# A change to a kernel

A Trainium2 kernel in raw Bass. Each change is traced through the code before it is run; then its result is given, and at the end why.

## The inputs

From the reference program:

~~~python
kernel_name = 'mk_decoder_preln_d4_seqx_r8_a0a6e4'
~~~

The reference program's inputs, by name, type and shape:

~~~text
x: float32 [16, 128, 128]
ctx_1024: float32 [16, 128, 128]
fside_SxS2_0: float32 [128, 128]
L0_attn_W_attn: float32 [128, 384]
L0_attn_W_proj: float32 [128, 128]
L0_xattn_ifgate_w: float32 [16, 384]
L0_xattn_ifgate_b: float32 [16]
L0_xattn_outnorm_w: float32 [128]
L0_ffn_w_gate: float32 [128, 8]
L0_ffn_w_noise: float32 [128, 8]
L0_ffn_Wd: float32 [8, 128, 64]
L0_ffn_bd: float32 [8, 64]
L0_ffn_Wu: float32 [8, 64, 128]
L0_ffn_bu: float32 [8, 128]
L1_attn_rotation_params: float32 [16, 8]
L1_attn_entangle_params: float32 [16, 8]
L1_xattn_ln_g: float32 [128]
L1_xattn_ln_b: float32 [128]
L1_xattn_cln_g: float32 [128]
L1_xattn_cln_b: float32 [128]
L1_xattn_Wq: float32 [128, 1024]
L1_xattn_Wkv: float32 [128, 128]
L1_xattn_Wo: float32 [1024, 128]
L1_xattn_Wff1: float32 [128, 1024]
L1_xattn_Wff2: float32 [512, 128]
L1_ffn_W1: float32 [512, 128]
L1_ffn_b1: float32 [512]
L1_ffn_W2: float32 [128, 512]
L1_ffn_b2: float32 [128]
L1_ffn_scale: float32 []
L2_attn_W_in: float32 [128, 512]
L2_attn_conv_w: float32 [256, 1, 4]
L2_attn_conv_b: float32 [256]
L2_attn_W_x: float32 [256, 96]
L2_attn_W_dt: float32 [64, 256]
L2_attn_b_dt: float32 [256]
L2_attn_A_log: float32 [256, 16]
L2_attn_D_param: float32 [256]
L2_attn_W_out: float32 [256, 128]
L2_xattn_W_q: float32 [128, 1024]
L2_xattn_W_k: float32 [128, 1024]
L2_xattn_W_v: float32 [128, 1024]
L2_xattn_W_out: float32 [1024, 128]
L2_xattn_b_out: float32 [128]
L2_ffn_w_gate: float32 [352, 128]
L2_ffn_w_up: float32 [352, 128]
L2_ffn_w_down: float32 [128, 352]
L3_attn_Wq: float32 [128, 512]
L3_attn_bq: float32 [512]
L3_attn_Wk: float32 [128, 512]
L3_attn_bk: float32 [512]
L3_attn_Wv: float32 [128, 512]
L3_attn_bv: float32 [512]
L3_attn_Wo: float32 [512, 128]
L3_attn_bo: float32 [128]
L3_attn_alpha: float32 [8, 64]
L3_attn_aug_param: float32 [1, 8, 64]
L3_attn_ln_scale: float32 [128]
L3_attn_ln_bias: float32 [128]
L3_xattn_w: float32 [1, 1, 128]
L3_xattn_u: float32 [1, 1, 128]
L3_ffn_gate_w: float32 [14, 128]
L3_ffn_w1: float32 [14, 128, 256]
L3_ffn_b1: float32 [14, 256]
L3_ffn_w2: float32 [14, 256, 128]
L3_ffn_b2: float32 [14, 128]
~~~

## The kernel

This version passes the check below. Parts that the changes do not touch are left out, as marked.

~~~python
from contextlib import ExitStack
import numpy as np
import concourse.bass as bass
from concourse import mybir
from concourse.alu_op_type import AluOpType as ALU
F32 = mybir.dt.float32
BF16 = mybir.dt.bfloat16
U32 = mybir.dt.uint32
I32 = mybir.dt.int32
ACT = mybir.ActivationFunctionType
AX = mybir.AxisListType
P = 128
NB = 16
D = 128
QUAD = 4
NQ = NB // QUAD
TOK = NB * P
QT = QUAD * P
# ... lines 19 to 21 left out
LAYOUT = {
    "const": dict(ident=(128, 128), mask_qk=(128, 128), mask_kq=(128, 128), decay=(128, 128),
                  heads=(128, 16), heads16=(128, 8), sel_e=(24, 512), low=(128, 84), rows3=(128, 32), pair16=(128, 2)),
    "l0_attn": dict(wq=(128, 128), wk=(128, 128), wv=(128, 128), wo=(128, 128)),
    "l0_mlstm": dict(wg=(128, 48), bias=(128, 2), gain=(128, 128)),
    "l0_moe": dict(wg=(128, 8), wd=(128, 512), bd=(128, 4), wu=(128, 512), bu=(24, 128)),
# ... lines 28 to 34 left out
    "l2_ffn": dict(wg=(128, 384), wu=(128, 384), wd=(128, 352)),
# ... lines 36 to 71 left out
        self.nc, self.G, self.tag, self.stack, self.sems = nc, G, tag, ExitStack(), []
# ... lines 73 to 106 left out
def row_stats(nc, s, src, eps, twice=False):
    HALF = NB // 2
# ... lines 109 to 123 left out
        both, apart, spread, apart2 = (small[:, n, bs] for n in range(4))
# ... lines 125 to 151 left out
def variances(nc, dve, own, done, G, bs, eps, twice, link=None):
    st, both, apart, spread = (G.st[:, bs], *(G.spread[:, n, bs] for n in range(3)))
# ... lines 154 to 162 left out
    nc.vector.tensor_scalar(G.rs[:, bs], apart, 1.0 / D, eps, ALU.mult, ALU.add).then_inc(done, 1)
def scales(nc, pool, own, done, G, bs, eps, twice):
    rs, rs2, var, neg_half = G.rs[:, bs], G.rs2[:, bs], G.var[:, bs], G.neg_half[:, bs]
    power = nc.gpsimd.tensor_tensor(rs, rs, neg_half, ALU.pow)
    if not twice:
        power.then_inc(done, 1)
# ... lines 169 to 175 left out
    nc.gpsimd.tensor_tensor(rs, rs, rs2, ALU.mult).then_inc(done, 1)
# ... lines 177 to 182 left out
    def __init__(self, nc, G, s, first=NB - QUAD, twice=False, eps=1e-5):
        self.nc, self.G, self.first, self.twice, self.eps = nc, G, first, twice, eps
# ... lines 185 to 187 left out
        G.begun = self
# ... lines 189 to 210 left out
class Rest:
    def __init__(self, nc, G, s, begun):
        self.nc, self.G, self.first, self.applied, self.twice, self.eps = nc, G, begun.first, begun.applied, begun.twice, begun.eps
# ... lines 214 to 221 left out
    def share(self, b, me):
        return (b % QUAD == QUAD - 1) == bool(me)
    def early(self, eng, ops, me, q=None):
        for b in range(self.applied, self.first):
            if self.share(b, me) and q in (None, b // QUAD):
                normal(ops, self.G, b).then_inc(self.normed[me], 1)
    def late(self, eng, ops, me, q=None):
        eng.wait_ge(self.scaled, 1)
        for b in range(self.first, NB):
            if self.share(b, me) and q in (None, b // QUAD):
                normal(ops, self.G, b).then_inc(self.normed[me], 1)
    def wait_normed(self, pe, q):
        for me in range(2):
            after(pe, self.normed[me], sum(self.share(b, me) for b in range(self.applied, QUAD * (q + 1))))
class Lead:
    def __init__(self, nc, G, s, weights, banks, gT=None, bT=None):
        self.nc, self.G, self.weights, self.banks, self.gT, self.bT = nc, G, weights, banks, gT, bT
        self.spent, G.spent = G.spent, []
        for handle in G.cleared:
            nc.release_semaphore(handle)
        G.cleared = []
        begun, G.begun = G.begun, None
# ... lines 244 to 251 left out
        nc, G = self.nc, self.G
# ... lines 253 to 258 left out
    def scalar(self, act, q):
        nc, G = self.nc, self.G
        act.wait_ge(self.turned, q + 1)
        dst, bank = G.xnT[:, q * QUAD:(q + 1) * QUAD, :], heads4(G.ps[:, self.banks[q], :])
# ... lines 263 to 268 left out
def layernorm(nc, G, tag, weights, src=None, outT=None, eps=1e-5, gT=None, bT=None, also=None, also_act=None,
              also_pool=None, also_pe=None, fetch=None, more=(), twice=False):
    outT = G.xnT if outT is None else outT
    begun = None
    if src is None:
        src, begun, G.begun = (lambda b: G.x[:, b, :]), G.begun, None
    first, G.started = not G.started, True
    spent, G.spent = G.spent, []
    for handle in G.cleared:
        nc.release_semaphore(handle)
    G.cleared = []
# ... lines 280 to 365 left out
def wide_attention(nc, G, cfg, gT=None, bT=None):
    U, DV, HALF = 2, 64, 4
    STEPS = NB * U
# ... lines 369 to 372 left out
    with Scope(nc, G, cfg.tag) as s:
# ... lines 374 to 386 left out
        (b_made, b_set, x_ready, p_made, q_set, k_set, v_set, scored, bias_added, maxed, exped, inverted, normed, turned,
         copied, summed, o_copied, out_made, added) = (s.sem(n) for n in (
             "b_made", "b_set", "x_ready", "p_made", "q_set", "k_set", "v_set", "scored", "bias_added", "maxed", "exped",
# ... lines 390 to 392 left out
        engine = {name: eng for name, _, _, _, eng in cfg.proj}
# ... lines 394 to 399 left out
        def due(D, late):
            found = [(name, D // U + ahead_of) for name, parity, late_, ahead_of, _ in cfg.proj if (parity, late_) == (D % U, late)]
            return [(name, b) for name, b in found if b < NB] if D < STEPS else []
        def finished(D):
            b = (D - 4) // U
            return b if D >= 4 and D % U == 0 and b < NB else None
        order = [(name, 0) for name in first]
        for D in range(STEPS + 3):
# ... lines 408 to 415 left out
        def wait_taken(eng, m):
# ... lines 417 to 421 left out
            elif name == "kv":
# ... lines 423 to 429 left out
        def _(pe):
            def project(name, b):
# ... lines 432 to 438 left out
                elif name[0] == "v":
                    c0 = 512 * int(name[1])
                    mm = nc.tensor.matmul(bank, cfg.kvT[:, b, :], cfg.w["v"][:, c0:c0 + 512], start=True, stop=True)
                else:
                    tokens = G.xnT if name[0] == "q" else cfg.kvT
# ... lines 444 to 448 left out
            def scores(D):
                b, u = D // U, D % U
                pe.wait_ge(q_set, U * b + u + 1)
                pe.wait_ge(k_set, U * b + u + 1 if own else b + 1)
                if cfg.bias:
                    after(pe, bias_added, 2 * D)
                else:
                    after(pe, exped, 2 * (D - 1))
# ... lines 457 to 469 left out
            def times_v(D):
                b, u = D // U, D % U
                pe.wait_ge(copied, 2 * D + 2)
                pe.wait_ge(v_set, U * b + u + 1 if own else b + 1)
# ... lines 474 to 486 left out
            def finish(b):
                pe.wait_ge(o_copied, U * (b + 1))
# ... lines 489 to 501 left out
            for D in range(STEPS + 3):
# ... lines 503 to 508 left out
                if D < STEPS:
                    scores(D)
                if 2 <= D < STEPS + 2:
                    times_v(D - 2)
                if 1 <= D < STEPS + 1:
# ... lines 514 to 518 left out
                if 1 <= D < STEPS + 1:
# ... lines 520 to 524 left out
        def take(eng, me, name, b):
# ... lines 526 to 530 left out
            if name[0] in "qk":
                after(eng, scored, U * (b - 1))
            if name[0] == "v" or name == "kv":
                after(eng, summed, U * (b - VS + 1))
# ... lines 535 to 537 left out
            elif name[0] == "v":
                c0 = 512 * int(name[1])
                copy(v_sb[:, b % VS, c0:c0 + 512], bank).then_inc(v_set, 1)
            elif name[0] == "q":
# ... lines 542 to 547 left out
        def _(act):
            def take_o(D):
                b, u = D // U, D % U
# ... lines 551 to 553 left out
            def exponentials(D, n):
# ... lines 555 to 561 left out
                ins.then_inc(exped, 1)
# ... lines 563 to 570 left out
            for D in range(STEPS + 2):
                if own and 2 <= D:
                    take_o(D - 2)
                if D < STEPS:
# ... lines 575 to 582 left out
                if D < STEPS:
# ... lines 584 to 591 left out
        def _(dve):
            def maximum(D, n):
                if n == 0:
                    dve.wait_ge(scored, D + 1)
                after(dve, exped, 2 * (D - 2) + n + 1)
                values = S_of(D, n)
                if cfg.bias:
                    values = biased[:, D % 2, n, :]
                    nc.vector.tensor_tensor(values, S_of(D, n), cfg.bias(D % U, n), ALU.add).then_inc(bias_added, 1)
# ... lines 601 to 606 left out
            def invert(D, n):
                dve.wait_ge(exped, 2 * D + n + 1)
                after(dve, normed, 2 * (D - 2) + n + 1)
                nc.vector.reciprocal(recip[:, D % 2, n, :], row_sum[:, D % 2, n, :]).then_inc(inverted, 1)
            def add(b):
                dve.wait_ge(out_made, b + 1)
                if cfg.b_out is not None and b % QUAD == 0:
                    dve.wait_ge(x_ready, b // QUAD + 1)
                nc.vector.tensor_tensor(G.x[:, b, :], G.x[:, b, :], ring("out", b)[:, 0:P], ALU.add).then_inc(added, 1)
                if ahead:
                    dve.wait_ge(added, b + 1)
                    ahead.stats(b)
# ... lines 619 to 626 left out
            for D in range(STEPS + 3):
                if D < U and cfg.bias_ready:
                    cfg.bias_ready(dve, D)
                if 1 <= D < STEPS + 1:
                    invert(D - 1, 1)
                if D < STEPS:
# ... lines 633 to 638 left out
                if 1 <= D < STEPS + 1:
# ... lines 640 to 642 left out
                if D < STEPS:
# ... lines 644 to 646 left out
                if 1 <= D < STEPS + 1:
# ... lines 648 to 654 left out
                if cfg.beside and D < STEPS:
# ... lines 656 to 658 left out
        def _(pool):
# ... lines 660 to 664 left out
            for D in range(STEPS):
# ... lines 666 to 671 left out
                if cfg.b_out is not None and D % (U * QUAD) == 1:
                    q = D // (U * QUAD)
                    x = G.x[:, q * QUAD:(q + 1) * QUAD, :]
                    nc.gpsimd.tensor_tensor(x, x, b_rows[:].unsqueeze(1).broadcast_to([P, QUAD, P]), ALU.add).then_inc(x_ready, 1)
                if ahead and D == U * ahead.first + 3:
                    ahead.scales(pool)
                if ahead and D > U * ahead.first + 3 and ahead.applied < ahead.first:
                    ahead.apply(pool, nc.gpsimd, 3)
def narrow_attention(nc, G, tag, w=None, q_scale=None, prepare=None):
    H, DH, U, VP = 16, 8, 2, 32
    SCALE = DH ** -0.5
    STEPS = NB * U
    projected = w is not None
# ... lines 685 to 688 left out
    first, G.started = not G.started, True
    with Scope(nc, G, tag) as s:
# ... lines 691 to 704 left out
        (masked, p_made, p_taken, q_set, v_set, k_ready, scored, maxed, exped, row_summed, row_inverted, evened, turned, copied, summed,
         o_copied, o_turned, inverted, normed, out_made, added, consts, rest_seen) = (s.sem(n) for n in (
             "masked", "p_made", "p_taken", "q_set", "v_set", "k_ready", "scored", "maxed", "exped", "row_summed", "row_inverted",
# ... lines 708 to 712 left out
        DONE = OUT_LAG + U * ahead.first
        Q, K, V, E = (slice(n * P, (n + 1) * P) for n in range(4))
        block = s.block()
        at = lambda t: (t // U, t % U)
# ... lines 717 to 728 left out
        def _(pe):
            def project(b):
# ... lines 731 to 733 left out
                tokens = G.xnT[:, b, :]
# ... lines 735 to 737 left out
            def scores(t):
# ... lines 739 to 742 left out
                after(pe, exped, t - 1)
# ... lines 744 to 752 left out
            def turn(t):
                if projected:
                    pe.wait_ge(evened, t + 1)
                else:
                    pe.wait_ge(exped, t + 1)
# ... lines 758 to 783 left out
            def finish(b):
# ... lines 785 to 790 left out
                else:
                    pe.wait_ge(o_copied, U * (b + 1))
# ... lines 793 to 797 left out
            if projected:
                for _ in range(6):
                    nc.tensor.matmul(G.ps[:, O_BANK, 0:P], G.c["ident"], G.c["decay"], start=True, stop=True)
# ... lines 801 to 809 left out
            for t in range(STEPS + OUT_LAG + 1):
                b, s_ = at(t)
                if t < STEPS:
# ... lines 813 to 821 left out
                if T_LAG <= t < STEPS + T_LAG:
# ... lines 823 to 825 left out
                if V_LAG <= t < STEPS + V_LAG:
# ... lines 827 to 830 left out
                if 0 <= v < STEPS and v % U == U - 1:
                    finish(v // U)
        @block.scalar
        def _(act):
            def take(b):
# ... lines 836 to 838 left out
                after(act, scored, U * (b - 1))
# ... lines 840 to 842 left out
                after(act, summed, U * (b - 3))
                heads = G.ps[:, X_BANK, V].rearrange("p (i j d) -> p j i d", i=4, j=4)
                nc.scalar.copy(v_heads[:, b % 4], heads).then_inc(p_taken, 1)
            def take_o(t):
                b, s_ = at(t)
                if projected:
                    if s_ == U - 1:
# ... lines 850 to 862 left out
            for t in range(STEPS + V_LAG + 1):
                b, s_ = at(t)
                if t < STEPS:
# ... lines 866 to 873 left out
                    ins.then_inc(exped, 1)
# ... lines 875 to 880 left out
                if V_LAG <= t < STEPS + V_LAG:
                    take_o(t - V_LAG)
        @block.vector
        def _(dve):
            def sums(t):
                dve.wait_ge(exped, t + 1)
# ... lines 887 to 900 left out
            def add(b):
                dve.wait_ge(out_made, b + 1)
                nc.vector.tensor_tensor(G.x[:, b, :], G.x[:, b, :], G.ps[:, X_BANK, E], ALU.add).then_inc(added, 1)
# ... lines 904 to 932 left out
            for t in range(STEPS + OUT_LAG + 1):
                b, s_ = at(t)
                if t < STEPS:
                    dve.wait_ge(scored, t + 1)
                    after(dve, exped, t - 1)
                    nc.vector.tensor_reduce(neg_max[:, t % 2, :], by_head(S_of(t), 8), AX.X, ALU.max, negate=True).then_inc(maxed, 1)
                if projected and 1 <= t < STEPS + 1:
                    sums(t - 1)
                if projected and t < 2:
                    lead.rest.late(dve, nc.vector, 0, t + 1 + t)
# ... lines 943 to 949 stand in the diff
                    dve.wait_ge(turned, v + 1)
                    after(dve, summed, v - 1)
                    if projected:
                        nc.vector.tensor_tensor(probsT[:, v % 2, :, :], by_head(T_all, 8),
                                                G.c["decay"].unsqueeze(1).broadcast_to([P, 8, P]), ALU.mult).then_inc(copied, 1)
                    else:
                        nc.vector.tensor_copy(probsT[:, v % 2, :, :], by_head(T_all, 8)).then_inc(copied, 1)
                v = t - OUT_LAG
# ... lines 958 to 963 stand in the diff
            def keys(b):
                if projected:
                    pool.wait_ge(q_set, b + 1)
                    source = k_sb[:, b % 2, :]
                else:
                    lead.wait(pool, b)
                    source = G.xnT[:, b, :]
                after(pool, scored, U * (b - 1))
# ... lines 972 to 975 left out
                if not projected:
                    after(pool, summed, U * (b - 3))
# ... lines 978 to 985 left out
            for t in range(STEPS + OUT_LAG + 1):
                b, s_ = at(t)
                if projected and 0 < t <= STEPS:
# ... lines 989 to 996 left out
                if t == (STEPS if projected else DONE):
# ... lines 998 to 1013 left out
class Wkv:
    SCANS, PIECES = 4, 8
    def __init__(self, nc, G, s):
        self.nc, self.G, self.w = nc, G, G.w["l3_rwkv"]
# ... lines 1018 to 1032 left out
        nc, G = self.nc, self.G
# ... lines 1034 to 1039 left out
        quad = slice(t // 4 * QUAD, (t // 4 + 1) * QUAD)
# ... lines 1041 to 1044 left out
    def decay(self, pool):
        nc, keep = self.nc, self.keep
        for rows in (self.ek, self.ekv):
            nc.gpsimd.memset(rows[:, :, 0:1], 0.0)
            nc.gpsimd.memset(rows[:, :, 1 + P:2 + P], 0.0)
        link = Link(pool, self.zeroed)
        link(nc.gpsimd.memset(keep[:], 0.0))
        link(nc.gpsimd.memset(keep[:, :, 1:1 + P], 1.0))
        pool.wait_ge(self.ew_set, 1)
        flat = keep[:].rearrange("p b t -> p (b t)")
        nc.gpsimd.tensor_scalar(flat, flat, self.ew[:, 0:1], None, ALU.mult)
    def gpsimd(self, pool, t, wait_keys):
        nc, G = self.nc, self.G
        if t == 0:
            self.decay(pool)
# ... lines 1060 to 1101 left out
        quad = slice(q * QUAD, (q + 1) * QUAD)
# ... lines 1103 to 1105 left out
        quad = slice(q * QUAD, (q + 1) * QUAD)
# ... lines 1107 to 1125 left out
def swiglu(nc, G, w, wkv):
    CH = 4
    LAST = NQ - 1
    OUT = 4, 5
    with Scope(nc, G, "swiglu") as s:
# ... lines 1131 to 1136 left out
        def _(pe):
            def up(n):
                q, c = n // CH, n % CH
                after(pe, multiplied, n - 1)
                for bank, chunk in ((2 * (c % 2), CH + c), (2 * (c % 2) + 1, c)):
                    mm = nc.tensor.matmul(G.ps[:, bank, :], w["wff1"][:, chunk * P:(chunk + 1) * P],
                                          G.xnT[:, q * QUAD:(q + 1) * QUAD, :], start=True, stop=True)
# ... lines 1144 to 1164 left out
        def _(dve):
            def add(q):
                dve.wait_ge(out_made, q + 1)
                x = G.x[:, q * QUAD:(q + 1) * QUAD, :]
                nc.vector.tensor_tensor(x, x, heads4(G.ps[:, OUT[q % 2], :]), ALU.add).then_inc(added, 1)
                dve.wait_ge(added, q + 1)
            for n in range(NQ * CH):
# ... lines 1172 to 1179 left out
                elif n < 6:
                    wkv.sum(dve, LAST, n - 4)
                elif 7 <= n < 7 + QUAD:
# ... lines 1183 to 1207 left out
        self.nc, self.G, self.w = nc, G, G.w["l2_mamba"]
# ... lines 1209 to 1220 left out
        nc, G = self.nc, self.G
# ... lines 1222 to 1224 left out
        nc, G, TAPS = self.nc, self.G, self.TAPS
# ... lines 1226 to 1231 left out
        nc, G = self.nc, self.G
# ... lines 1233 to 1236 left out
        nc, G, w, NS = self.nc, self.G, self.w, self.NS
# ... lines 1238 to 1253 left out
        nc, G = self.nc, self.G
# ... lines 1255 to 1266 left out
def l1_ffn(nc, G, kept):
# ... lines 1268 to 1270 left out
    with Scope(nc, G, "l1_ffn") as s:
# ... lines 1272 to 1295 left out
        def _(pool):
# ... lines 1297 to 1300 left out
            for q in range(NQ):
                pool.wait_ge(lead.stored, q + 1)
                quad = slice(q * QUAD, (q + 1) * QUAD)
                nc.gpsimd.tensor_tensor(even_at[:, quad, :].rearrange("p b (i r) -> p b i r", r=ROWS),
                                        along(G.xnT[:, quad, 9:24:2], [P, QUAD, 8, ROWS]),
                                        FOURS.rearrange("p (i r) -> p i r", r=ROWS).unsqueeze(1).broadcast_to([P, QUAD, 8, ROWS]), ALU.mult)\
                  .then_inc(placed, 1)
                for r in range(ROWS):
                    ins = nc.gpsimd.tensor_copy(odd_at[:, quad, r, r:r + 13:4], G.xnT[:, quad, 10:17:2])
# ... lines 1310 to 1315 left out
        def _(pe):
            def prepare(q):
# ... lines 1318 to 1322 left out
                for c in range(CH):
                    nc.tensor.matmul(near_ps[32 * c:32 * c + QUAD, :], G.xnT[:, quad, 2 + 2 * c], G.xnT[:, quad, :], start=True, stop=True)
                for c in range(CH):
                    mm = nc.tensor.matmul(even_ps[32 * c:32 * c + QUAD, :], G.xnT[:, quad, 1 + 2 * c], G.c["ident"], start=True, stop=True)
# ... lines 1327 to 1334 left out
            def up(q):
                for c in range(CH):
                    after(pe, gelued, CH * (q - 1) + c + 1)
                    nc.tensor.matmul(G.ps[:, c, :], w["w1"][:, c * P:(c + 1) * P], G.xnT[:, q * QUAD:(q + 1) * QUAD, :],
# ... lines 1339 to 1407 left out
            def add(q):
                dve.wait_ge(out_made, q + 1)
                dve.wait_ge(biased, q + 1)
                x = G.x[:, q * QUAD:(q + 1) * QUAD, :]
                nc.vector.tensor_tensor(x, x, heads4(G.ps[:, OUT[q % 2], :]), ALU.add).then_inc(added, 1)
# ... lines 1413 to 1474 left out
def top_two(nc, dve, own, G, logits, top8, work, gates, n, nb=NB, link=None):
# ... lines 1476 to 1496 left out
def l0_mlstm_and_moe(nc, G):
    wm = G.w["l0_moe"]
    E, CH = 8, 4
    w = G.w["l0_mlstm"]
    H, DH, CAP, EPS = 8, 16, 15.0, 5e-5
# ... lines 1502 to 1504 left out
    with Scope(nc, G, "l0_mlstm") as s:
# ... lines 1506 to 1520 left out
        decay = s.sb("decay", [P, 2, H, P])
# ... lines 1522 to 1527 left out
        (prepared, gates_made, gates_set, logs_set, own, own_pool, rows_set, floor_set, cols_turned,
         cols_set, spread, high_set, high_taken, split_set, q_ready, e_made, s_made, exped, multiplied, summed, o_copied,
         o_turned, o_read, squared, ms_set, rrms_set, evened, added, half_set) = (s.sem(n) for n in (
             "prepared", "gates_made", "gates_set", "logs_set", "own", "own_pool", "rows_set",
             "floor_set", "cols_turned", "cols_set", "spread", "high_set", "high_taken", "split_set", "q_ready",
             "e_made", "s_made", "exped", "multiplied", "summed", "o_copied", "o_turned", "o_read", "squared", "ms_set", "rrms_set",
# ... lines 1534 to 1548 left out
        (n_ready, n_scaled, n_normed, n_turned, n_stored, rated, less_set, less_exped, picked_set, gates_turned, gates_stored,
         m_blank, split3, made, relued, m_multiplied, out_made, m_added, c_normed, c_turned, c_stored) = (s.sem(n) for n in (
             "n_ready", "n_scaled", "n_normed", "n_turned", "n_stored", "rated", "less_set", "less_exped", "picked_set", "gates_turned",
# ... lines 1552 to 1554 left out
        def prepare(dve):
# ... lines 1556 to 1559 left out
            wg = w["wg"].rearrange("p (a g h) -> p a g h", a=3, g=2)
            fourfold = lambda a: a.unsqueeze(2).broadcast_to([P, 2, 4, H])
            steps = lambda a: a.rearrange("p g (k c) -> p g k c", c=40)[:, :, :, 0:H]
            nc.vector.tensor_copy(steps(wq[:]), fourfold(wg[:, 0, :, :]))
            nc.vector.tensor_tensor(steps(wkv[:]), fourfold(wg[:, 1, :, :]), fourfold(wg[:, 2, :, :]), ALU.add)
# ... lines 1565 to 1575 left out
            nc.vector.tensor_copy(thrice[:], G.c["ident"].rearrange("p (q k) -> p q k", q=NQ).unsqueeze(2)
                                  .broadcast_to([P, NQ, 3, 32]))
            for n in range(2):
                nc.vector.memset(minus[:, n, 0:32 * (n + 1)], 0.0)
        layernorm(nc, G, "l0_mlstm", "l0_mlstm", more=("ctxT", "ctx1", "l0_moe", "l1_xattn"), also=prepare)
        ahead = Ahead(nc, G, s)
# ... lines 1582 to 1588 stand in the diff
        def _(pe):
            for gate in (1, 0):
                for k in range(4):
                    for weights_of, tokens in ((wq, G.xnT), (wkv, G.ctxT)):
                        for j in range(4):
                            mm = nc.tensor.matmul(G.ps[32 * j:32 * j + 32, G_BANK[gate], 0:P], weights_of[:, gate, 32 * k:32 * k + 32], tokens[:, 4 * j + k, :],
                                                  start=k == 0 and weights_of is wq, stop=k == 3 and weights_of is wkv, skip_group_check=True)
                mm.then_inc(gates_made, 1)
            def score(b):
                pe.wait_ge(q_ready, b // QUAD + 1)
                after(pe, multiplied, b)
                for r in range(4):
                    rows = slice(32 * r, 32 * r + 32)
                    mm = nc.tensor.matmul(G.ps[:, S_BANK[r], 0:2 * P], G.ctxT[rows, b, :],
                                          q_pair[rows, b, :, :], start=True, stop=True)
                if b == NB - 2:
# ... lines 1605 to 1614 stand in the diff
                    nc.tensor.matmul(G.ps[:, R_BANK, :], G.ident_bf[:], G.mask_kq_bf[:].unsqueeze(1).broadcast_to([P, 4, P]),
                                     start=True, stop=True)
            score(0)
            pe.wait_ge(gates_set, 1)
            keep_clock(6)
# ... lines 1620 to 1638 left out
            def exponents(b):
                if b == 0:
                    pe.wait_ge(split_set, 2)
                after(pe, exped, b)
# ... lines 1643 to 1674 left out
            def turn_tokens(q):
                pe.wait_ge(n_normed, QUAD * (q + 1))
                pe.wait_ge(gates_stored, q)
                for j in range(QUAD):
                    mm = nc.tensor.transpose(G.ps[:, N_BANK, j * P:(j + 1) * P], G.xn[:, q * QUAD + j, :], G.c["ident"])
# ... lines 1680 to 1686 stand in the diff
            def turn_gates(q):
                pe.wait_ge(picked_set, q + 1)
                if q == 0:
                    pe.wait_ge(multiplied, NB)
                for j in range(QUAD):
# ... lines 1692 to 1694 left out
            def make(q, c):
                pe.wait_ge(n_stored, q + 1)
                pe.wait_ge(gates_stored, q + 1)
                if (q, c) == (0, 0):
                    pe.wait_ge(exped, NB)
# ... lines 1700 to 1702 left out
                nc.tensor.matmul(G.ps[:, bank, :], wm["wd"][:, c * P:(c + 1) * P], G.xnT[:, quad(q), :], start=True, stop=True)
                nc.tensor.matmul(G.ps[:, bank + 1, :], spread3[:, c * P:(c + 1) * P], gatesT3[:, q % 2, :], start=True, stop=True)\
                  .then_inc(made, 1)
            def give(q):
                pe.wait_ge(m_multiplied, CH * (q + 1))
                after(pe, m_added, q)
                for j in range(QUAD):
                    tok = slice(j * P, (j + 1) * P)
                    for c in range(CH):
                        nc.tensor.matmul(G.ps[:, Y_BANK, tok], gated[:, q % 2, c, tok], wm["wu"][:, c * P:(c + 1) * P],
# ... lines 1713 to 1720 left out
                for j in range(QUAD):
                    mm = nc.tensor.transpose(G.ps[:, C_BANK, j * P:(j + 1) * P], G.wkv[:, q * QUAD + j, :], G.c["ident"])
                mm.then_inc(c_turned, 1)
            for b in range(NB):
                exponents(b)
# ... lines 1726 to 1731 stand in the diff
            turn_gates(0)
            for q in range(NQ):
                make(q, 0)
                if q == 0:
                    turn(NB - 2)
# ... lines 1737 to 1742 left out
                if q + 1 < NQ:
                    rate(q + 1)
# ... lines 1745 to 1749 left out
        def _(act):
# ... lines 1751 to 1778 left out
            def take_tokens(q):
                act.wait_ge(n_turned, q)
                nc.scalar.copy(G.xnT[:, quad(q), :], heads4(G.ps[:, N_BANK, :])).then_inc(n_stored, 1)
            for b in range(NB):
                act.wait_ge(e_made, b + 1)
                after(act, multiplied, b - 1)
                nc.scalar.activation(decay[:, b % 2, :, :].rearrange("p (k h) t -> p k (h t)", k=2), G.ps[:, 0:2, :],
                                     ACT.Exp).then_inc(exped, 1)
# ... lines 1787 to 1790 left out
            def exponentials(q):
                act.wait_ge(less_set, q + 1)
# ... lines 1793 to 1798 left out
            def relu(q, c):
                act.wait_ge(made, CH * q + c + 1)
                after(act, m_multiplied, CH * q + c - 1)
                nc.scalar.activation(hidden[:, c % 2, :], G.ps[:, M_BANK[c % 2], :], ACT.Relu, bias=wm["bd"][:, c:c + 1])\
# ... lines 1803 to 1826 left out
        def _(dve):
# ... lines 1828 to 1869 left out
            def spreads(q):
                link.catch()
                variances(nc, dve, own, n_ready, G, quad(q), 1e-5, False, link)
            def normals(q):
                dve.wait_ge(n_scaled, q + 1)
# ... lines 1875 to 1884 stand in the diff
            def share(q):
                dve.wait_ge(less_exped, q + 1)
                link(nc.vector.tensor_tensor(gates[:], gates[:], weight[:], ALU.mult))
                link(nc.vector.tensor_reduce(total[:], gates[:], AX.X, ALU.add))
                link(nc.vector.reciprocal(total[:], total[:]))
                link(nc.vector.tensor_scalar(total[:], total[:], 0.5, None, ALU.mult))
                link(nc.vector.tensor_tensor(gates[:], gates[:], along(total[:], [P, QUAD, E]), ALU.mult))
                after(dve, gates_turned, q)
                for n in range(2):
                    link(nc.vector.tensor_copy(gates3[:, :, n, :], gates[:]))
                    link(nc.vector.tensor_tensor(gates[:], gates[:], gates3[:, :, n, :], ALU.subtract))
                nc.vector.tensor_copy(gates3[:, :, 2, :], gates[:]).then_inc(picked_set, 1)
# ... lines 1897 to 1900 left out
                  .then_inc(m_multiplied, 1)
            def add(q):
                dve.wait_ge(out_made, q + 1)
                nc.vector.tensor_tensor(G.x[:, quad(q), :], G.x[:, quad(q), :], heads4(G.ps[:, Y_BANK, :]), ALU.add).then_inc(m_added, 1)
                dve.wait_ge(m_added, q + 1)
# ... lines 1906 to 1917 stand in the diff
                dve.wait_ge(s_made, b + 1)
                after(dve, summed, b - 1)
# ... lines 1920 to 1934 stand in the diff
            normals(1)
            gate(0, 1)
            normalize(PAIRS - 1)
            moments(PAIRS - 2)
            gate(0, 2)
# ... lines 1940 to 1942 left out
            choose(1)
            close(PAIRS - 4)
            share(1)
            close(PAIRS - 3)
            spreads(2)
# ... lines 1948 to 1954 left out
            choose(2)
            close(PAIRS - 2)
            share(2)
            close(PAIRS - 1)
            spreads(3)
# ... lines 1960 to 1965 left out
            choose(3)
            for b in range(NB)[quad(0)]:
                ahead.stats(b)
            share(3)
# ... lines 1970 to 1984 left out
        def _(pool):
            nc.gpsimd.memset(minus_half[:], -0.5).then_inc(half_set, 1)
            for q in range(NQ):
# ... lines 1988 to 1992 left out
                nc.gpsimd.tensor_tensor(q_pair[:, quad(q), :, :], G.xnT[:, quad(q), :].unsqueeze(2).broadcast_to([P, QUAD, 2, P]),
# ... lines 1994 to 2020 left out
def l2_mamba(nc, G, kept):
# ... lines 2022 to 2026 left out
    LAST = NQ * NS - 1
# ... lines 2028 to 2033 left out
    with Scope(nc, G, "l2_mamba") as s:
# ... lines 2035 to 2070 left out
        def _(pe):
            def convolve(q, half, tap):
# ... lines 2073 to 2077 left out
                mm = nc.tensor.matmul(bank4(X_BANK[half])[:, :, back:], w_conv[:, half, tap, :],
                                      G.xnT[:, q * QUAD:(q + 1) * QUAD, 0:P - back], start=back == 0, stop=tap == 0)
                if tap == 0:
                    mm.then_inc(conv_made, 1)
            def z_branch(q, half):
# ... lines 2083 to 2086 left out
                nc.tensor.matmul(G.ps[:, X_BANK[half], :], w["w_in"][:, (2 + half) * P:(3 + half) * P],
                                 G.xnT[:, q * QUAD:(q + 1) * QUAD, :], start=True, stop=True).then_inc(z_made, 1)
# ... lines 2089 to 2094 left out
            def x_step(q):
                for half in range(2):
                    mm = nc.tensor.matmul(G.ps[:, XD_BANK, :], w["w_x"][:, half * P:(half + 1) * P], xc[:, half, :, :],
                                          start=half == 0, stop=half == 1)
                mm.then_inc(xd_made, 1)
# ... lines 2100 to 2154 left out
            x_step(0)
            take_high(0, 0)
            steps(0, 0)
            take_high(0, 1)
            steps(0, 1)
            spread_b(0)
            spread_c(0)
            for t in range(LAST + 1):
# ... lines 2163 to 2168 stand in the diff
                    add_state(t - 2, 0)
                if n >= 3 or (n == 0 and q > 0):
                    add_state(t - 2, 1)
                if t < LAST:
                    spread_c(t + 1)
# ... lines 2174 to 2186 left out
                if q + 1 < NQ:
                    if n in (4, 5, 8, 9):
                        first = {4: 0, 5: 2, 8: 4, 9: 6}[n]
                        convolve(q + 1, *order[first])
                        convolve(q + 1, *order[first + 1])
                    if n == 10:
# ... lines 2193 to 2199 stand in the diff
                    if n == 13:
                        take_high(q + 1, 1)
                        steps(q + 1, 1)
            for t, half in ((LAST - 1, 1), (LAST, 0), (LAST, 1)):
                add_state(t, half)
# ... lines 2205 to 2209 left out
        def _(act):
# ... lines 2211 to 2232 left out
            def take_xd(q):
                act.wait_ge(xd_made, q + 1)
                after(act, dt_made, 2 * q)
                after(act, out_made, 2 * (q - 1))
                nc.scalar.copy(xd, G.ps[:, XD_BANK, :]).then_inc(xd_copied, 1)
# ... lines 2238 to 2241 left out
            def decay(t, half):
                q, n = at(t)
                act.wait_ge(tanh_set, 2 * q + half + 1)
                after(act, (h0_set, h1_set)[half], t)
                nc.scalar.activation(bank4(DA_BANK[half])[:, :, 1:], th[:, q % 2, half, :, 1:], ACT.Exp,
                                     scale=a_scale[:, half, n:n + 1], bias=a_bias[:, half, n:n + 1]).then_inc((dA0_set, dA1_set)[half], 1)
            def copy_b(t):
                if both_on_dve(t):
                    return
                act.wait_ge(b_made, t + 1)
                after(act, dBx1_pool, pool_fed(t) - 1)
                nc.scalar.copy(b_sb[:, pool_fed(t) % 2, :, :], bank4(B_BANK)).then_inc(b_copied, 1)
# ... lines 2254 to 2263 left out
            take_xd(0)
            take_high(0, 1)
            tanh(0, 0)
            take_bc(0)
            tanh(0, 1)
            copy_b(0)
            act.wait_ge(zeroed, 1)
            decay(0, 0)
# ... lines 2272 to 2287 stand in the diff
                if n == 2:
                    branch_z(q, 1)
                    branch_z(q, 0)
                if q + 1 < NQ:
                    if n in (6, 9):
# ... lines 2293 to 2300 stand in the diff
        def _(dve):
            def step_size(q, half):
                dve.wait_ge(tanh_set, 2 * q + half + 1)
                nc.vector.scalar_tensor_tensor(dtx[:, q % 2, half, :, :], th[:, q % 2, half, :, :], MIDDLE / SPAN, xc[:, half, :, :],
                                               ALU.add, ALU.mult).then_inc((dtx0_set, dtx1_set)[half], 1)
# ... lines 2306 to 2330 left out
            def scan(t, half):
                if half == 0:
                    dve.wait_ge(dBx0_set, t + 1)
                elif both_on_dve(t):
# ... lines 2335 to 2350 left out
            def add(q):
                dve.wait_ge(out_made, 2 * (q + 1))
                x = G.x[:, q * QUAD:(q + 1) * QUAD, :]
                nc.vector.tensor_tensor(x, x, bank4(OUT_BANK), ALU.add).then_inc(added, 1)
# ... lines 2355 to 2426 left out
def fp4(nc, link, src, out, work, small, done):
# ... lines 2428 to 2440 left out
    v.tensor_tensor(out, blocks(scaled), along(scale, [P, n, FP4]), ALU.mult).then_inc(done, 1)
def l2_ffn_and_l3(nc, G):
    wf, w, we = G.w["l2_ffn"], G.w["l3_attn"], G.w["l3_moe"]
    I, IC = 352, [(0, 128), (128, 128), (256, 96)]
    H, DH, CH = 8, 64, 4
    E, EC = 14, 2
    LAST = NQ - 1
    with Scope(nc, G, "l23") as s:
# ... lines 2449 to 2459 left out
        x_step = h_step[:, 0:QT]
        xqT = s.sb("xqT", [P, QT])
        decay = s.sb("decay", [P, CH])
# ... lines 2463 to 2482 left out
        both, apart, spread, mean, ve, rs = (small[:, n, :] for n in range(6))
# ... lines 2484 to 2501 left out
        nothing = s.sb("nothing", [P, D])
# ... lines 2503 to 2525 left out
        (own, blank, dec_set, q_made, q_set, qk_set, s_made, s_copied, s_turned, shifted, exped, p_set, p_turned, p_copied,
         v_made, p_made, v_set, fed_set, aug_set, prod_set, o_set, out_made, out_copied, keep_set, var_ready, rstd, applied, added) = (s.sem(n) for n in (
             "own", "blank", "dec_set", "q_made", "q_set", "qk_set", "s_made", "s_copied", "s_turned", "shifted", "exped", "p_set",
# ... lines 2529 to 2533 left out
        (m_turned, m_copied, rated, less_max, e_exped, gates_set, gates_turned, gates_copied, h1_made, gelued, y_made, summed,
         bias_made, biased, finished, stored) = (s.sem(n) for n in (
             "m_turned", "m_copied", "rated", "less_max", "e_exped", "gates_set", "gates_turned", "gates_copied", "h1_made",
             "gelued", "y_made", "summed", "bias_made", "biased", "finished", "stored"))
        G.stored = True
# ... lines 2539 to 2555 left out
        quad = lambda q: slice(q * QUAD, (q + 1) * QUAD)
# ... lines 2557 to 2560 left out
        def _(sp):
            def load_rows(q):
                sp.wait_ge(scattered, 16 * 2 * QUAD * (q + 1))
                after(sp, rows_up, GROUPS * (q - 1))
                if q == 0:
                    sp.wait_ge(s_made, NQ)
# ... lines 2567 to 2597 left out
        def _(pe):
            def turn_weights():
                for n, rows_of in enumerate((wf["wg"], wf["wu"])):
# ... lines 2601 to 2681 left out
            def queries_keys(q):
                pe.wait_ge(t_copied, q + 1)
                after(pe, fed_set, CH * q)
                for c in range(CH):
# ... lines 2686 to 2690 left out
                    nc.tensor.matmul(G.ps[:, Q_BANK[c % 2], :], w["wq"][:, c * P:(c + 1) * P], G.xnT[:, quad(q), :], start=True, stop=True)
                    nc.tensor.matmul(G.ps[:, K_BANK[c % 2], :], w["wk"][:, c * P:(c + 1) * P], G.xnT[:, quad(q), :], start=True, stop=True)\
# ... lines 2693 to 2697 left out
            def attend(q):
                def v(c):
                    after(pe, fed_set, CH * q + max(c - 1, 0))
                    pe.wait_ge(q_set, CH * (q + 1))
                    nc.tensor.matmul(G.ps[:, V_BANK[c % 2], :], w["wv"][:, c * P:(c + 1) * P], G.xnT[:, quad(q), :], start=True, stop=True)\
# ... lines 2703 to 2710 left out
                mm.then_inc(s_made, 1)
# ... lines 2712 to 2721 left out
                else:
                    rate(0)
# ... lines 2724 to 2754 left out
            def rate(q):
                pe.wait_ge(m_copied, q + 1)
                after(pe, less_max, q)
                after(pe, biased, q - 1)
                if q == 0:
                    pe.wait_ge(G.loaded["l3_moe"], 16)
                for j in range(QUAD):
                    mm = nc.tensor.matmul(G.ps[:, B_BANK, j * E:(j + 1) * E], G.xnT[:, q * QUAD + j, :], we["gate"], start=True, stop=True)
                mm.then_inc(rated, 1)
# ... lines 2764 to 2843 left out
            rate(1)
# ... lines 2845 to 2850 left out
            for n in range(PAIRS * NQ):
# ... lines 2852 to 2862 left out
                if n in (6, 17):
                    rate(2 + n // 17)
# ... lines 2865 to 2869 left out
        def _(act):
# ... lines 2871 to 2885 left out
            def take_attended(q):
                act.wait_ge(t_turned, q + 1)
                nc.scalar.copy(G.xnT[:, quad(q), :], heads4(G.ps[:, N_BANK, :])).then_inc(t_copied, 1)
# ... lines 2889 to 2905 left out
            def attend(q):
# ... lines 2907 to 2910 left out
                act.wait_ge(s_made, q + 1)
# ... lines 2912 to 2916 left out
                nc.scalar.activation(probs[:], probs[:], ACT.Exp, scale=DH ** -0.5).then_inc(exped, 1)
# ... lines 2918 to 2939 left out
            def take_tokens(q):
                act.wait_ge(m_turned, q + 1)
                nc.scalar.copy(G.xnT[:, quad(q), :], heads4(G.ps[:, M_BANK, :])).then_inc(m_copied, 1)
# ... lines 2943 to 2950 left out
            def choose(q, m):
                if m == 0:
                    act.wait_ge(owners_set, q + 1)
                    act.reg_load(numbers, owners[0:1, q, :])
                after(act, y_made, PAIRS * (q - 1) + (FIXED + m) // 2 + 1)
                e = act.snap(numbers[m], min_val=0, max_val=E - 1)
                nc.scalar.copy(chosen[:, m, :], we["experts"][:, bass.ds(e * X, X)]).then_inc(chosen_set, 1)
# ... lines 2958 to 2966 left out
            nc.scalar.activation(decay[:], w["alpha"], ACT.Sigmoid).then_inc(dec_set, 1)
# ... lines 2968 to 2995 left out
            for n in range(PAIRS * NQ):
# ... lines 2997 to 3005 left out
                if n % PAIRS < MORE:
                    choose(n // PAIRS, n % PAIRS)
        @block.vector
        def _(dve):
            link = Link(dve, own)
            def constants():
                dve.wait_ge(dec_set, 1)
                dve.wait_ge(blank, 6)
                link(nc.vector.tensor_scalar(fresh[:], decay[:], -1.0, 1.0, ALU.mult, ALU.add))
                for c in range(CH):
                    link.note(nc.vector.tensor_scalar(keep[:, c, :, :], keep[:, c, :, :], decay[:, c:c + 1], None, ALU.mult))
# ... lines 3017 to 3034 left out
            def scale_up(out_, scaled, scale, done):
                nc.vector.tensor_tensor(out_, blocks(scaled), along(scale, [P, scale.shape[1], FP4]), ALU.mult).then_inc(done, 1)
            def round_x(f):
# ... lines 3038 to 3042 left out
                find_steps(x_scaled[:], x_step)
                add_steps(x_scaled[:], x_step)
                take_steps_off(x_scaled[:], x_step, x_evened)
# ... lines 3046 to 3065 left out
            def add_down(f):
# ... lines 3067 to 3069 left out
                spreads(f, t_ready)
# ... lines 3071 to 3091 left out
            def spreads(q, ready):
                for b in range(NB)[quad(q)]:
                    link.note(nc.vector.bn_stats(G.st[:, b, :, :].rearrange("p a c -> p (a c)"), G.x[:, b, :]))
                link.catch()
                variances(nc, dve, own, ready, G, quad(q), 1e-5, False, link)
            def attended_spreads(q):
                dve.wait_ge(added, q + 1)
                spreads(q, r_ready)
            def received_spreads(q):
                dve.wait_ge(r_added, q + 1)
                spreads(q, m_ready)
# ... lines 3103 to 3111 left out
            def shares(q):
                dve.wait_ge(exped, q + 1)
# ... lines 3114 to 3131 left out
            def below_max(q):
                dve.wait_ge(rated, q + 1)
# ... lines 3134 to 3538 left out
def program(nc, aps, out, sublayers=None):
    stack = ExitStack()
    with stack:
        G = State()
        def sb(name, shape, dt=F32):
            return stack.enter_context(nc.sbuf_tensor(name, shape, dt))
        G.x = sb("x", [P, NB, D])
        G.xn = sb("xn", [P, NB, D])
        G.xnT = sb("xnT", [P, NB, P])
        G.ctxT = sb("ctxT", [P, NB, P])
        G.ctx1_flat = sb("ctx1", [P, NB * 8 * 17 + 16])
        G.ctx1 = G.ctx1_flat[:, 0:NB * 8 * 17].rearrange("p (b k) -> p b k", b=NB)
        G.odd_at = G.ctx1_flat[:, 0:TOK]
        G.wkv = sb("wkv", [P, NB, P])
        G.wkv_rows = G.ctxT
        G.aps, G.out = aps, out
        G.st = sb("st", [P, NB, 2, 3])
        G.spread = sb("spread", [P, 3, NB])
        G.mean, G.rs, G.rs2, G.var, G.neg_half = (sb(name, [P, NB]) for name in ("mean", "rs", "rs2", "var", "neg_half"))
        G.ones = sb("ones", [P, 512])
        G.ident_bf = sb("ident_bf", [P, P], BF16)
        G.rows3_bf = sb("rows3_bf", [P, 32], BF16)
        G.mask_qk_bf = sb("mask_qk_bf", [P, P], BF16)
        G.mask_kq_bf = sb("mask_kq_bf", [P, P], BF16)
# ... lines 3563 to 3566 left out
        for group in LAYOUT:
# ... lines 3568 to 3571 left out
            elif group == "l3_moe":
# ... lines 3573 to 3576 left out
        G.c = G.w["const"]
        G.c["ones_row"] = G.ones[0:1, 0:P]
        G.ps = stack.enter_context(nc.psum_tensor("ps", [P, 8, 512], F32))
# ... lines 3580 to 3586 left out
def constants():
# ... lines 3588 to 3592 left out
    decay = np.where(back >= 0, values[np.clip(back, 0, P - 1)], 0.0)
# ... lines 3594 to 3602 left out
    return dict(ident=np.eye(P), mask_qk=later, mask_kq=later.T, decay=decay.T, heads=heads, heads16=heads16, sel_e=sel_e,
# ... lines 3604 to 3617 left out
def laid_out(a):
# ... lines 3619 to 3622 left out
    L["l0_mlstm"] = dict(wg=by_rows(gates.T), bias=np.tile(a["L0_xattn_ifgate_b"].reshape(2, 8), (1, NB)).T,
                         gain=np.broadcast_to(a["L0_xattn_outnorm_w"], (P, D)))
    L["l0_moe"] = dict(wg=a["L0_ffn_w_gate"], wd=a["L0_ffn_Wd"].transpose(1, 0, 2).reshape(D, 512),
# ... lines 3626 to 3643 left out
    L["l2_ffn"] = dict(wg=rows352(a["L2_ffn_w_gate"]), wu=rows352(a["L2_ffn_w_up"]), wd=a["L2_ffn_w_down"])
# ... lines 3645 to 3686 left out
~~~

## The check

Each version is built for the chip and then run in the instruction-level simulator with its race detector on. The run must end, and the outputs must be finite and agree with the reference within bounds. A version can fail by a data race, a semaphore race, a deadlock, NaN or inf, wrong values, a read of memory that it has not written, or a refusal by the build. The simulator fills memory that was never written with NaN and refuses most reads of bytes that still belong to an earlier tile.

## Change 1, to the kernel above

~~~diff
--- before.py
+++ after.py
@@ -943,7 +943,7 @@
                 if projected and t == 0:
                     lead.rest.late(dve, nc.vector, 0, 2)
                 done = t - OUT_LAG
-                if projected and 0 <= done < STEPS and done % U == U - 1:
+                if projected and t < STEPS and 0 <= done < STEPS and done % U == U - 1:
                     add(done // U)
                 if T_LAG <= t < STEPS + T_LAG:
                     v = t - T_LAG
@@ -958,6 +958,8 @@
                 if 0 <= v < STEPS and v % U == U - 1:
                     if not projected:
                         normalize(v // U)
+                    elif t >= STEPS:
+                        add(v // U)
                     seen(v // U)
         @block.gpsimd
         def _(pool):
@@ -1582,7 +1584,7 @@
         c_mean, c_rs, c_rstd, c_stats, c_scales = row_stats(nc, s, lambda b: context[:, b, :, :], 1e-5)
         E_BANK, S_BANK, O_BANK, R_BANK, G_BANK = (0, 1), (2, 3, 4, 5), 6, 7, (6, 7)
         M_BANK, Y_BANK, N_BANK, C_BANK = (0, 2), 4, 5, 7
-        l_at = lambda q: G.ps[:, 2 if q == 0 else 6, 2 * P:2 * P + QUAD * E]
+        l_at = lambda q: G.ps[:, 1 if q == 0 else 6, 2 * P:2 * P + QUAD * E]
         quad = lambda q: slice(q * QUAD, (q + 1) * QUAD)
         block = s.block()
         @block.tensor
@@ -1605,10 +1607,6 @@
                     pe.wait_ge(n_normed, QUAD)
                     for j in range(QUAD):
                         mm = nc.tensor.transpose(G.ps[:, 4 + j // 2, (2 + j % 2) * P:(3 + j % 2) * P], G.xn[:, j, :], G.c["ident"])
-                if b == NB - 1:
-                    pe.wait_ge(n_stored, 1)
-                    for j in range(QUAD):
-                        mm = nc.tensor.matmul(l_at(0)[:, j * E:(j + 1) * E], G.xnT[:, j, :], wm["wg"], start=True, stop=True)
                 mm.then_inc(s_made, 1)
             def keep_clock(n):
                 for _ in range(n):
@@ -1680,7 +1678,10 @@
                 mm.then_inc(n_turned, 1)
             def rate(q):
                 pe.wait_ge(n_stored, q + 1)
-                pe.wait_ge(less_set, q)
+                if q == 0:
+                    pe.wait_ge(exped, NB)
+                else:
+                    pe.wait_ge(less_set, q)
                 for j in range(QUAD):
                     mm = nc.tensor.matmul(l_at(q)[:, j * E:(j + 1) * E], G.xnT[:, q * QUAD + j, :], wm["wg"], start=True, stop=True)
                 mm.then_inc(rated, 1)
@@ -1726,6 +1727,8 @@
                 if b > 0:
                     times_v(b - 1)
                     score(b)
+                if b == NB - 1:
+                    rate(0)
                 if b > 1:
                     turn(b - 2)
             times_v(NB - 1)
@@ -1875,10 +1878,7 @@
                 for b in range(NB)[quad(q)]:
                     normal(nc.vector, G, b).then_inc(n_normed, 1)
             def choose(q):
-                if q == 0:
-                    dve.wait_ge(s_made, NB)
-                else:
-                    dve.wait_ge(rated, q)
+                dve.wait_ge(rated, q + 1)
                 link(nc.vector.tensor_copy(logits[:].rearrange("p b e -> p (b e)"), l_at(q)))
                 top_two(nc, dve, own, G, logits[:], top8[:], work[:], gates[:], E, QUAD, link)
                 nc.vector.tensor_tensor(less[:], logits[:], along(top8[:, :, 0], [P, QUAD, E]), ALU.subtract).then_inc(less_set, 1)
@@ -1906,12 +1906,6 @@
             for b in range(NB):
                 if b == NB - 3:
                     normals(0)
-                if b == NB - 2:
-                    dve.wait_ge(s_made, b + 1)
-                    nc.vector.tensor_copy(G.xnT[:, quad(0), :].rearrange("p (n b) t -> p n (b t)", n=2), G.ps[:, 4:6, 2 * P:4 * P])\
-                      .then_inc(n_stored, 1)
-                if b == NB - 1:
-                    choose(0)
                 if b >= 4 and b % 2 == 0:
                     normalize((b - 4) // 2)
                 dve.wait_ge(exped, b + 1)
@@ -1920,15 +1914,21 @@
                 nc.vector.tensor_tensor(weights[:, b % 2, :, :].rearrange("p (r i) t -> p r (i t)", r=4), G.ps[:, 2:6, 0:2 * P],
                                         decay[:, b % 2, :, :].rearrange("p (r i) t -> p r (i t)", r=4), ALU.mult)\
                   .then_inc(multiplied, 1)
+                if b == NB - 4:
+                    spreads(0)
+                if b == NB - 2:
+                    nc.vector.tensor_copy(G.xnT[:, quad(0), :].rearrange("p (n b) t -> p n (b t)", n=2), G.ps[:, 4:6, 2 * P:4 * P])\
+                      .then_inc(n_stored, 1)
+                if b == NB - 1:
+                    choose(0)
                 if b >= 5 and b % 2 == 1:
                     moments((b - 5) // 2)
+                if b == NB - 1:
+                    share(0)
                 if b >= 9 and b % 2 == 1:
                     close((b - 9) // 2)
-                if b == 11:
-                    spreads(0)
                 if b > 1:
                     normal_context(b - 2)
-            share(0)
             spreads(1)
             normalize(PAIRS - 2)
             gate(0, 0)
@@ -2163,6 +2163,8 @@
                 q, n = at(t)
                 if t < LAST:
                     spread_b(t + 1)
+                if n == 12 and q + 1 < NQ:
+                    x_step(q + 1)
                 if t < 2:
                     lead.tensor(pe, 2 + t)
                 if n == 3:
@@ -2193,7 +2195,6 @@
                         x_bc(q + 1, 1)
                     if n == 11:
                         x_bc(q + 1, 0)
-                        x_step(q + 1)
                     if n == 12:
                         take_high(q + 1, 0)
                         steps(q + 1, 0)
@@ -2272,16 +2273,18 @@
             copy_c(0)
             for t in range(LAST + 1):
                 q, n = at(t)
+                if t < LAST:
+                    copy_b(t + 1)
+                decay(t, 1)
                 if q + 1 < NQ:
                     if n in (12, 13):
                         take_high(q + 1, n - 12)
                     if n == 14:
                         take_bc(q + 1)
                 if t < LAST:
-                    copy_b(t + 1)
-                decay(t, 1)
-                if t < LAST:
                     decay(t + 1, 0)
+                    if n == 12 and q + 1 < NQ:
+                        take_xd(q + 1)
                     copy_c(t + 1)
                 if t < 2:
                     lead.scalar(act, 2 + t)
@@ -2293,8 +2296,6 @@
                         branch_x(q + 1, {6: 1, 9: 0}[n])
                     if n in (7, 9):
                         tangent_x({7: 1, 9: 0}[n])
-                    if n == 11:
-                        take_xd(q + 1)
                     if n in (12, 13):
                         tanh(q + 1, n - 12)
         @block.vector
~~~

### Trace

1. The diff, in order.
- narrow_attention, vector: for `t >= STEPS`, `add(done // U)` moves from before the `probsT` copy to the `v = t - OUT_LAG` block. It touches `out_made`, `added`, G.x and columns E of X_BANK.
- l0: `l_at(0)` moves from bank 2 to bank 1, columns 256..287.
- `score(b)`: the gate matmuls for b == 15, with `pe.wait_ge(n_stored, 1)`, are removed.
- `rate(q)`: q == 0 now waits `exped` 16. `rate(0)` is called at b == 15 after `score(15)` and increments `rated`.
- `choose(q)`: every q now waits `rated` q + 1.
- l0 vector loop: the copy into xnT (`n_stored`) and `choose(0)` go from before the multiply to after it. `spreads(0)` moves from b = 11 to b = 12, and `share(0)` moves into b = 15.
- l2_mamba, PE: `x_step(q+1)` goes from n == 11 to early n == 12.
- l2_mamba, ACT: `copy_b(t+1)` and `decay(t, 1)` come before `take_high`/`take_bc`. `take_xd(q+1)` goes from n == 11 to n == 12, after `decay(t+1, 0)`.

2. The moved `add`: is any block added twice or lost? `done` and `v` in the second block are both t - OUT_LAG, and the two sites split on t < STEPS and t >= STEPS, so each block is added once. `seen(v // U)` still follows. Can the earlier copy wait on the add it overtook? It waits `turned` v + 1, raised by PE's turn in trip t, and `summed` v - 1, from an earlier step. PE prints turn and times_v before `finish(v // U)` in the same trip, so neither printed wait needs this trip's add. The waits inside `finish` are left out.

3. `l_at(0)` in bank 1. E_BANK is (0, 1), and ACT reads `G.ps[:, 0:2, :]` for each exponential. Trip b = 15 on PE runs exponents(15), times_v(14), score(15), rate(0). `pe.wait_ge(exped, NB)` means ACT's 16th read is complete. The matmuls then write columns 256..287 of bank 1, 32 fp32 columns, with `start=True`. `make(0, 0)` is the next printed writer of banks 0 and 1, and it waits `gates_stored` 1. The gates come from `share(0)`, later on DVE than the read in `choose(0)`. Bank 1 is properly handed over.

4. Counts of `rated`: rate(0) gives 1, rate(1) gives 2, and so on. `choose(q)` waits q + 1, so each read follows its own quad's matmuls. For q >= 1, `less_set` q still shows that the previous logits were read. Other waits on `rated` in l0, if any, are left out.

5. Can b = 15 stall? ACT's exponential 15 needs `e_made` 16 and `multiplied` 14. DVE's multiply 14 needs `exped` 15 and `s_made` 15, then raises `multiplied` to 15, and the copy raises `n_stored` to 1. PE passes score(15) on `multiplied` 15. DVE multiply 15 takes `exped` 16 and `s_made` 16. rate(0) takes `n_stored` 1 and `exped` 16, and `choose(0)` takes `rated` 1. No cycle appears. `share(0)` waits `less_exped` 1, which ACT's `exponentials(0)` gives after `less_set` 1. ACT's lines between its loop and that call are left out.

6. The `n_stored` copy at b = 14: is its source ready without the removed wait? The removed `dve.wait_ge(s_made, b + 1)` with b = 14 is the same value that precedes the multiply. In score(14) the last transpose carries `s_made`, and matmuls complete in program order, so the transposed tokens have landed.

7. The same copy against later writers. DVE reads `G.ps[:, 4:6, 2 * P:4 * P]`, which is banks 4 and 5, columns 256..511, all 128 partitions. The next PE writer is score(15): S_BANK = (2, 3, 4, 5), each written by `nc.tensor.matmul(G.ps[:, S_BANK[r], 0:2 * P], ...)`. Its gate is `after(pe, multiplied, b)`, so `multiplied` >= 15. The increments run one per multiply: b = 0 gives 1, b = 7 gives 8, b = 14 gives 15. The 15th comes from the multiply in DVE trip 14.

8. Before the change, DVE trip 14 ran the copy and then the multiply. VectorE is strict FIFO and the multiply's completion raised `multiplied` to 15, so score(15) followed the copy. Now trip 14 runs the multiply, raises 15, and only then starts the copy. Does another wait order score(15) behind it? `q_ready` 4 is from Pool, long before. exponents(15) waits `exped` 15, which precedes multiply 14. times_v(14) consumes the multiply's result; its lines are left out. The printed waits on `n_stored` are in `rate` and `make`, after score(15). The removed block's wait also came after the four score matmuls, so the copy's old position was what kept the banks apart.

9. The byte ranges differ: PE writes columns 0..255 and DVE reads 256..511. Does that close it? The Trainium skill's PSUM page says a TensorE write and a VectorE read in one bank and quadrant collide even at disjoint columns, and that guarding must be by bank and quadrant. Each score matmul covers all four quadrants, and so does the copy. Banks 4 and 5 are therefore in conflict. times_v(14) and the matmuls to banks 2 and 3 come first, so actual overlap depends on timing, but nothing printed orders the pair.

10. `spreads(0)` at b = 12: `normals(0)` at b = 13 waits `n_scaled` 1, and score(14) waits `n_normed` 4. DVE reaches both without needing score(14), so this holds. `choose(0)` then `share(0)` keep their order, with only `moments(5)` between them.

11. Mamba PE: `x_step(q+1)` now runs at n = 12 before `take_high(q+1, 0)` and `steps(q+1, 0)`, which stand later in the same trip. xc is made by branch_x on ACT at n = 6 and 9 and on DVE at n = 8 and 10, which is earlier. ACT at n = 12 runs take_high(q+1, 0), then decay(t+1, 0), then take_xd(q+1), while the prologue runs take_xd(0) before take_high(0, 1). Whether ACT's `take_high` needs `xd` through PE cannot be told, because its body is left out. If it did, PE and ACT would wait on each other; the printed lines do not show it. `take_xd` keeps its own waits, and `tanh(q+1, 0)` still follows it.

12. Weighing: the counts, the bank 1 handover and the narrow add hold on the printed lines. The firm finding is in l0 at b = 14 and 15, where the copy from banks 4 and 5 falls behind the `multiplied` increment that frees score(15) to write them. The doubt is whether the checker counts disjoint columns of a bank whose overlap in time is uncertain. The ACT order in mamba is a lesser, unseen risk. The forecast is a race report on the PSUM banks.

Verdict before the run: it fails with a data race (chance of passing: 36 in 100).

### Result

The version failed with a data race.

~~~text
PsumBankConflict: PSUM bank conflict (core 0): PE WRITE(ps) and the earlier DVE READ(ps) both use PSUM bank 4, partitions 0-31, and nothing orders them: the earlier instruction is DVE instruction #357 and engine PE is only synchronized with DVE instructions through #356.
Prior Instruction I-3749 : DVE TensorCopy out=[dt.float32@xnT_set:[[2048, 128], [1, 512]]] in=[dt.float32@ps_set+2304:[[4096, 128], [512, 2], [1, 256]]]  update:S[l0_mlstm_n_stored]++1
Current Instruction I-2976 :  PE Matmult out=[dt.float32@ps_set+2048:[[4096, 128], [1, 256]]] in=[dt.float32@l0_mlstm_q_pair_set+265984:[[4096, 32], [1, 256]], dt.float32@ctxT_set+132992:[[2048, 32], [1, 128]]] start_tensor_calc=True stop_tensor_calc=True tile_size=(32, 128) tile_position=(64, 0) 
~~~

## Trying a fix

Steps 7 to 9 found it: DVE #357 is the copy that raises `n_stored`, #356 evidently the multiply behind `multiplied` 15, and I-2976 is a `score(15)` matmul writing bank 4. A wait on `n_stored` before those matmuls supplies the order and keeps the copy after the multiply.

~~~diff
--- before.py
+++ after.py
@@ -1600,4 +1600,6 @@
                 pe.wait_ge(q_ready, b // QUAD + 1)
                 after(pe, multiplied, b)
+                if b == NB - 1:
+                    pe.wait_ge(n_stored, 1)
                 for r in range(4):
                     rows = slice(32 * r, 32 * r + 32)
~~~

The wait covers all the `score(15)` matmuls, so both banks 4 and 5 are handed over. The copy needs only multiply 14, which needs nothing of `score(15)`, so no cycle arises, and no count changes. The wait in `rate(0)` becomes redundant. What remains is a second fault hidden by the first: left-out waits around `share(0)` in l0, and mamba's `take_high` now ahead of `take_xd`. Chance of passing: 77 in 100.

The patched version passed the check.

The pass confirms that the wait orders `score(15)` behind the copy and that none of the forecast's feared left-out waits fails in the simulator; the patched version was not run on a chip. The patch cures the fault. It also holds the matmuls with r = 0 and 1, to banks 2 and 3, which gives up their overlap with the copy. Another place to mend is DVE trip 14, with the copy after the wait on `s_made` and before the multiply, at the cost of that moved line.

## Why change 1 failed

The deciding rule is the one in the Trainium skill's PSUM page: two engines must be kept apart by bank and quadrant, even at disjoint columns. Before the change the copy stood ahead of the multiply on DVE, so the multiply's increment covered it. On a chip, accesses that overlap in time raise `PSUM_COLLISION` and can return wrong data; `times_v(14)` and the matmuls to banks 2 and 3 come first on PE, so overlap is possible but not shown.

The trace in hindsight. The trace's forecast was right. Step 8 decided it, with the banks and the gate from step 7 and the rule for disjoint columns from step 9. Recounted, these hold: columns 256..511 against 0..255, banks 4 and 5, gate value 15.

Step 2 rested on left-out parts of `finish`, step 5 on left-out ACT lines, step 8 on the unseen bodies of `times_v` and of `turn`, which PE also calls between `score(14)` and `score(15)`, and on Pool's left-out lines for `q_ready`, step 10 on the left-out lines that raise `n_scaled`, and step 11 on the body of ACT's `take_high`. The message closes step 8's doubt, since nothing unseen ordered PE behind the copy. The patched version passes with the moves of steps 2, 3, 5, 10 and 11 kept, so in the simulator none of them stalls or races; the chip stays untested there.

To carry over. When a PSUM read is moved behind the instruction whose semaphore frees another engine to write that bank, check that some wait still covers the read itself, by bank and quadrant even where the columns are disjoint.
